# Selective-scan block with gated residual and top-6 routed feed-forward layer

A Trainium2 kernel in raw Bass, and a series of changes to it. Each change is traced through the code, then its result is given.

The kernel takes four batches of 256 positions through a convolution, a selective scan, a gated residual and normalisation, and a feed-forward layer of shared and routed experts cut into 24 pairs of hidden tiles. PE, ACT, DVE and Pool each run their own part of the same step lists: `HEAD` holds the opening work, `OPEN` the steps after it, and `THIS` and `NEXT` the steps of later batches that ride beside a batch's pairs. For each pair PE fills one of four `z` buffers, ACT applies Relu in place, DVE scales the result into `hg`, and PE's second layer follows `SKEW` = 3 pairs behind into `acc` (in the final batch its second half goes into `dA[0]`). `misc` is PSUM scratch shared by `xin`, `mean`, `var`, `logits`, `turn` and `ez3`, and `ez` is a second name for the convolution buffer `cv`. Counting semaphores raised by the producing instructions order all of this across engines.

## The inputs

The reference program's inputs, by name, type and shape:

~~~text
x: float32 [4, 256, 256]
ctx_1024: float32 [4, 256, 128]
L0_xattn_in_proj_w: float32 [256, 128]
L0_xattn_conv_w: float32 [256, 4]
L0_xattn_conv_b: float32 [256]
L0_xattn_x_proj_w: float32 [40, 256]
L0_xattn_dt_proj_w: float32 [256, 8]
L0_xattn_dt_proj_b: float32 [256]
L0_xattn_A_log: float32 [256, 16]
L0_xattn_D: float32 [256]
L0_ffn_sw1: float32 [2, 256, 176]
L0_ffn_sb1: float32 [2, 176]
L0_ffn_sw2: float32 [2, 176, 256]
L0_ffn_sb2: float32 [2, 256]
L0_ffn_rw1: float32 [32, 256, 176]
L0_ffn_rb1: float32 [32, 176]
L0_ffn_rw2: float32 [32, 176, 256]
L0_ffn_rb2: float32 [32, 256]
L0_ffn_router_w: float32 [256, 32]
L0_ffn_router_b: float32 [32]
~~~

## The kernel

This version passes the check below. Parts that the changes do not touch are left out, as marked.

~~~python
from contextlib import ExitStack
import concourse.bass as bass
from concourse import mybir
F32 = mybir.dt.float32
F32R = mybir.dt.float32r
BF16 = mybir.dt.bfloat16
ALU = mybir.AluOpType
ACT = mybir.ActivationFunctionType
AX = mybir.AxisListType
P = 128
B, L, DX = 4, 256, 256
DC_IN = 128
KD = DX // P
NS, DR, KC = 16, 8, 4
NR, NSH, HID, TOPK = 32, 2, 176, 6
NT_S = -(-NSH * HID // P)
NT_R = NR * HID // P
NT = NT_S + NT_R
PAIRS = [[0, 1], [2]] + [[t, t + 1] for t in range(NT_S, NT, 2)]
NP = len(PAIRS)
NPR = NT_R // 2
NC = NS // 2
GROW = 16
GEXP = P // GROW
NG = NR // GEXP
NPART = HID // GROW
NBC = 2 * NS
NXA = NBC + DR
EPS = 1e-5
LOWEST = -3.0e38
HUGE = 3.0e38
WCH = 4
NW = -(-NT // WCH)
WRING = 4
BRING = 4
PAR = {}
# ... lines 37 to 41 left out
NPAR = _at
NPAR_EARLY = PAR["cb"][1]
ZB = 4
SKEW = 3
RING = 6
B2_AT = 4
SINGLE0 = NP - NPR
BURING = 4
UNITS = [(("bu", _c, _k), max(2 * _c + _k - 1, 0)) for _c in range(NC) for _k in range(KD)]
for _c in range(NC):
    for _k in range(KD):
        _u = 2 * _c + _k
        UNITS += [(("decay", _c, _k), max(_u - 1, 0)), (("scan", _c, _k), _u),
                  (("prod", _c, _k), _u), (("fold", _c, _k), _u)]
ZGATE = [("stats", 2), ("rs1", 3), ("nb1", 4), ("zz", 5), ("ez1", 6), ("ez2", 7), ("ez3", 8), ("zmul", 10)]
BACK = [("yfold", 16), ("x1", 17), ("x1s", 18), ("mean", 19), ("centre", 19), ("sq", 19), ("sqs", 19), ("var", 20), ("r2", 20), ("norm", 20), ("logits", 21),
        ("xh", 21), ("xl", 21), ("top", 21), ("ex", 22), ("gates", 22), ("turn", 23)]
THIS = UNITS + ZGATE + BACK
NEXT = [("xin", 14), ("cv0", 15), (("taps", 1, KC), 16), ("econv", 17), ("uclip", 17), ("usig", 18), ("u", 19), ("xall", 20),
        ("dtl", 21), ("dt", 21), ("sp", 22), ("over", 22), ("delta", 23)]
BEHIND = ("var", "logits", "xall", "dt", "turn")
HEAD = [(("warm", None, 11), 0), ("xin", 0), (("warm", None, 16), 0), ("cv0", 0), (("taps", 1, KC), 0), (("warm", "conv_done", 6), 0), ("econv", 0), ("uclip", 0),
        (("warm", "uclip_done", 8), 0), ("usig", 0), ("w1h", 0), ("w1l", 0), (("warm", "usig_done", 4), 0), ("u", 0), ("stats", 0), ("xall", 0),
        ("dtl", 0), ("w1h", 0), ("w1l", 0), ("dt", 0), ("sp", 0), ("over", 0), ("rs1", 0), ("w1h", 0), ("delta", 0), ("nb1", 0)]
HEAD += [(("bu", 0, _k), 0) for _k in range(KD)]
for _c in range(NC):
    HEAD += [(("decay", _c, _k), 0) for _k in range(KD)]
    HEAD += [(("bu", _c + 1, _k), 0) for _k in range(KD)] if _c + 1 < NC else []
    HEAD += [("w1l", 0)] if _c in (1, 3, 5, 6, 7) else []
    HEAD += [(n, 0) for n in ((), (), ("zz",), ("ez1",), ("ez2",), ("ez3",), ("zmul",), ())[_c]]
    HEAD += [("w1h", 0)] if _c in (1, 2, 4, 5) else []
    HEAD += [("xin", 1), ("cv0", 1)] if _c == NC - 1 else []
    for _k in range(KD):
        HEAD += [(("scan", _c, _k), 0), (("prod", _c, _k), 0)]
    HEAD += [(("sum", _c - 1), 0)] if _c else []
HEAD += [("w1h", 0), ("w1l", 0), (("warm", None, 12), 0), (("sum", NC - 1), 0), ("w1h", 0), ("w1l", 0), ("w1h", 0), ("w1l", 0),
         (("taps", 1, 2), 1), (("warm", None, 22), 0), ("w1h", 0), ("x1", 0), ("mean", 0), (("warm", None, 13), 0), (("taps", 2, 3), 1),
         ("centre", 0), ("sq", 0), ("w1l", 0), (("taps", 3, KC), 1), ("var", 0), ("econv", 1), ("uclip", 1), ("r2", 0),
         (("warm", None, 31), 0), ("norm", 0), ("usig", 1), ("xh", 0), ("logits", 0), ("w1h", 0), ("w1l", 0), ("u", 1), ("xl", 0),
         ("top", 0), ("ex", 0), ("xall", 1), ("gates", 0), ("dtl", 1)]
OPEN = [[("dt", 1), ("sp", 1), ("over", 1), ("delta", 1)],
        [("spread", 0), ("turn", 0)],
        [("acc_free", 0)] +
        [(n, 1) for n in (("bu", 0, 0), ("decay", 0, 0), ("bu", 0, 1), ("decay", 0, 1), ("bu", 1, 0), ("scan", 0, 0), ("prod", 0, 0),
                          ("decay", 1, 0), ("bu", 1, 1), ("scan", 0, 1), ("prod", 0, 1), ("decay", 1, 1), ("scan", 1, 0),
                          ("prod", 1, 0), ("fold", 1, 0), "stats")]]
SPLIT = []
BIG = 2.0 ** 63
def xattn_ffn_kernel(nc: bass.Bass, xT_d, xr_d, ctx_d, par_d, small_d, w1_d, w2_d, bc_d, gates_d, out_d):
    ctx = ExitStack()
    with ctx:
        def sb(name, shape, dt=F32):
            return ctx.enter_context(nc.sbuf_tensor(name, shape, dt))
        def ps(name, shape, dt=F32):
            return ctx.enter_context(nc.psum_tensor(name, shape, dt))
        def sem(name):
            return ctx.enter_context(nc.semaphore(name))
# ... lines 99 to 105 left out
        with nc.sbuf_tensor("bt", [P, BRING, 2, L], F32) as bt, nc.sbuf_tensor("ct", [P, BRING, 2, L], F32) as ct:
# ... lines 107 to 111 left out
        def pv(name):
            return par[:, PAR[name][0]:PAR[name][1]]
# ... lines 114 to 132 left out
        delta = sb("delta", [P, KD, L])
        du = sb("du", [P, KD, L])
        sz = sb("sz", [P, KD, L])
        bu = sb("bu", [P, BURING, 2 * L])
        pr = sb("pr", [P, KD, 2 * L])
        ya = sb("ya", [P, KD, 2 * L])
        x1 = sb("x1", [P, 2, KD, L])
        dtl = xd[NBC:NXA, :]
        sp, ez = e1, cv
        y = pr[:, :, 0:L]
        xs, sq = ya[:, :, L:2 * L], y
        wide = ya[:, :, 0:L]
        x1s, sqs = ya[:, 0, 0:L], ya[:, 1, 0:L]
        r2, n1, n2 = pr[:, 0, L:2 * L], pr[:, 1, L:2 * L], pr[:, 0, 0:L]
        xh = sb("xh", [P, 2, KD, L], F32R)
        xl = sb("xl", [P, 2, KD, L], F32R)
        lg = sb("lg", [P, 2, NR + 2])
        m8 = sb("m8", [P, 2, 8])
        nm = sb("nm", [P, 2])
        sink = sb("sink", [P, 1])
        rep = sb("rep", [P, 2, NR + 2])
        ex = sb("ex", [P, 2, NR])
        mask = sb("mask", [P, 2, NR])
        em = sb("em", [P, 2, NR])
        sm = sb("sm", [P, 2])
# ... lines 158 to 172 left out
        ld_b = [sem(f"ld_b_{i}") for i in range(BRING)]
        ld_c = [sem(f"ld_c_{i}") for i in range(BRING)]
        ld_w2 = [sem(f"ld_w2_{i}") for i in range(RING)]
        ld_g = [sem(f"ld_g_{i}") for i in range(2)]
        w1h_done, w1l_done = sem("w1h_done"), sem("w1l_done")
        dve_front_step, dve_z_step, dve_back_step, dve_router_step = (sem(n) for n in ("dve_front_step", "dve_z_step",
                                                                                        "dve_back_step",
                                                                                        "dve_router_step"))
        act_front_step, act_z_step = sem("act_front_step"), sem("act_z_step")
        aexp_done, aneg_done, const_done = sem("aexp_done"), sem("aneg_done"), sem("const_done")
        names = ["xin_done", "conv_done", "econv_done", "u_done", "xall_done", "dtl_done", "bc_spilled", "dt_done", "abs_done", "wide_done", "half_done", "half_added", "spread_done",
                 "v_done", "sp_done", "delta_done", "zz_done", "ez_done", "zmul_done", "bu_done", "da_ready",
                 "scan_done", "prod_done", "y_folded", "x1_done", "x1_halved", "sq_halved", "xs_done", "mean_done", "sq_done", "xc_done", "var_done", "r2_done",
                 "xh_done", "xl_done", "logits_done", "nm_done", "ex_done", "g34_done", "turned", "gates_done",
                 "z_ready", "relu_done", "hg_done", "ot_done", "stored", "spilled", "lnvar_done", "aggr_done", "rs1_done", "nb1_done",
                 "cv0_done", "y_added", "uclip_done", "usig_done", "hh_done", "hl_done", "w2h_done", "w2l_done",
                 "l2_done", "ones_done"]
        S = {n: sem(n) for n in names}
        block = ctx.enter_context(nc.Block())
        def wait_w2(eng, b, p):
            eng.wait_ge(ld_w2[p % RING], b * (16 * NP // RING) + 16 * (p // RING + 1))
        def wait_bc(eng, ld, b, c):
            eng.wait_ge(ld[c % BRING], b * (16 * NC // BRING) + 16 * (c // BRING + 1))
        def flat(t):
            return t[:, :, :].rearrange("p a b -> p (a b)")
        class Steps:
            def __init__(self, eng, s, per):
                self.eng, self.s, self.n, self.per, self.base = eng, s, per, per, 0
            def start(self, b):
                assert self.n == self.per, self.n
                self.n, self.base = 0, b * self.per
            def did(self, ins):
                ins.then_inc(self.s, 1)
                self.n += 1
            def wait(self):
                self.eng.wait_ge(self.s, self.base + self.n)
            def then(self, ins):
                self.did(ins)
                self.wait()
        def run(eng, pair, step):
            def beside(b, p, this=True, later=True):
                return ([(n, b + 1) for n, at in THIS if this and at == p] +
                        [(n, b + 2) for n, at in NEXT if later and at == p])
# ... lines 216 to 230 left out
        def before(b, p, d):
            return (b, p - d) if p >= d else (b - 1, p - d + NP)
        def exists(b, p, d):
            return not (type(b) is int and b == 0 and p < d)
        def split(b, p):
            return p in SPLIT or (type(b) is int and b == B - 1)
        def nth_split(b, p):
            return b * len(SPLIT) + sum(split(b, q) for q in range(p + 1))
        def final_batch(b):
            return type(b) is int and b == B - 1
        def total(b, k):
            return dA[0][:, 0, :] if k and final_batch(b) else acc[:, k, :]
        def first(b):
            return type(b) is int and b == 0
        def xin(b):
            return z[ZB - 1] if type(b) is int and b == 1 else misc
        def newton(b):
            return (z[1][:, 0, :], z[2][:, 0, :]) if first(b) else (n1, n2)
        def products(b, c):
            return (pr, ya)[c % 2] if first(b) else (pr if c else ya)
        @block.sync
        def _(eng):
# ... lines 253 to 257 left out
            for b in range(2):
                eng.dma_start(x1[:, b], xT_d[:, :, b, :]).then_inc(ld_xT, 16)
            def load_w1(i):
                a, e = i * WCH, min(NT, (i + 1) * WCH)
                if i >= WRING:
                    eng.wait_ge(w1l_done, i - WRING + 1)
                eng.dma_start(stage[:, i % WRING, 0:(e - a) * KD * P].rearrange("p (t m) -> p t m", m=KD * P),
                              w1_d[:, a:e, :]).then_inc(ld_w1[i % WRING], 16)
            def spill_bc(b):
                eng.wait_ge(S["dtl_done"], b + 1)
                eng.dma_start(bc_d[b % 2], xd[0:NBC, :]).then_inc(S["bc_spilled"], 16)
            def load_bc(b, c):
                if b * NC + c >= BRING:
                    eng.wait_ge(S["prod_done"], (b * NC + c - BRING + 1) * KD)
                else:
                    eng.wait_ge(S["bc_spilled"], 16)
                if c == 0:
                    eng.wait_ge(S["bc_spilled"], 16 * b + 16)
                for row, dst, ld in ((2 * c, bt, ld_b), (NS + 2 * c, ct, ld_c)):
                    eng.dma_start(dst[:, c % BRING], bc_d[b % 2, row:row + 2, :].rearrange(
                        "(o n) l -> o n l", o=1).broadcast_to([P, 2, L])).then_inc(ld[c % BRING], 16)
            def load_w2(p):
                t, n = PAIRS[p][0], len(PAIRS[p])
                eng.dma_start(w2[:, p % RING, 0:n, :], w2_d[:, t:t + n, :]).then_inc(ld_w2[p % RING], 16)
            def load_xr(b):
                eng.dma_start(xr[:, b % 2], xr_d[:, b]).then_inc(ld_xr, 16)
            def store(b):
                eng.wait_ge(S["ot_done"], b + 2)
                eng.dma_start(out_d[:, :, b, :], x1[:, b % 2]).then_inc(S["stored"], 16)
            def next_w2(b, p):
                eng.wait_ge(S["l2_done"], b * NP + p + 1)
                load_w2((p + RING) % NP)
            def load_gates(b, half):
                for g in (2 * half, 2 * half + 1):
                    eng.dma_start(gt[:, g, :], gates_d[b % 2, g * GEXP:(g + 1) * GEXP, :].rearrange(
                        "(e o) l -> e o l", o=1).broadcast_to([GEXP, GROW, L])).then_inc(ld_g[half], 16)
# ... lines 294 to 318 left out
            for b in range(B):
# ... lines 320 to 322 left out
                if b:
                    eng.wait_ge(S["hg_done"], (b - 1) * NP + SINGLE0 + NPART)
                    load_gates(b, 0)
                    eng.wait_ge(S["hg_done"], b * NP)
                load_gates(b, 1)
                for p in range(NP):
# ... lines 329 to 340 left out
                    if p == SKEW + 4 and 0 < b < B - 1:
                        eng.wait_ge(S["stored"], 16 * b + 16)
                        eng.dma_start(x1[:, (b + 1) % 2], xT_d[:, :, b + 1, :]).then_inc(ld_xT, 16)
                    if p == 8 and b + 2 < B:
                        eng.wait_ge(S["zz_done"], b + 1)
# ... lines 346 to 355 left out
            eng.wait_ge(S["half_added"], 1)
            eng.dma_start(out_d[:, 0, B - 1, :], x1[:, (B - 1) % 2, 0, :]).then_inc(S["stored"], 16)
            eng.wait_ge(S["ot_done"], B + 1)
            eng.dma_start(out_d[:, 1, B - 1, :], x1[:, (B - 1) % 2, 1, :]).then_inc(S["stored"], 16)
            eng.wait_ge(S["stored"], 16 * (B + 2))
        @block.tensor
        def _(pe):
            def sum_states(c):
                for k in range(KD):
                    for j in range(2):
                        if j == 0:
                            pe.wait_ge(S["prod_done"], c * KD + k + 1)
                        mm = pe.matmul(acc[:, k, :], ident, (pr, ya)[c % 2][:, k, j * L:(j + 1) * L],
                                       start=c + k + j == 0, stop=c == NC - 1 and j == 1, skip_group_check=True)
                mm.then_inc(S["y_added"], 1)
            def step(name, b):
                if name[0] == "sum":
# ... lines 373 to 379 left out
                elif name == "xin":
                    if first(b):
                        pe.wait_ge(ld_early, 32)
                    else:
                        pe.wait_ge(ld_ctx, 16 * b)
                        if not (type(b) is int and b == 1):
                            pe.wait_ge(S["gates_done"], b - 1)
                            pe.wait_ge(S["zmul_done"], b)
                    for k in range(KD):
                        mm = pe.matmul(xin(b)[:, k, :], win[:, k * P:(k + 1) * P], ctxT[:, b % 2, :], start=True, stop=True)
                    mm.then_inc(S["xin_done"], 1)
                elif name == "xall":
                    if first(b):
                        pe.wait_ge(ld_par, 32)
                    else:
                        pe.wait_ge(S["prod_done"], b * NC * KD)
                    pe.wait_ge(S["u_done"], b + 1)
                    for k in range(KD):
                        mm = pe.matmul(xdt[0:NXA, 0, :], xall[:, k, :], u[:, k, :], start=k == 0, stop=k == KD - 1)
                    mm.then_inc(S["xall_done"], 1)
                elif name == "dt":
                    pe.wait_ge(S["dtl_done"], b + 1)
                    for k in range(KD):
                        mm = pe.matmul(xdt[:, k, :], dtw[:, k * P:(k + 1) * P], dtl, start=True, stop=True)
                    mm.then_inc(S["dt_done"], 1)
                elif name == "mean":
                    if first(b):
                        pe.wait_ge(const_done, 3)
                    if first(b):
                        pe.wait_ge(S["x1_done"], 1)
                        for k in range(KD):
                            mm = pe.matmul(misc[:, 0, :], meanw[:], x1[:, 0, k, :], start=k == 0, stop=k == KD - 1)
                    else:
                        pe.wait_ge(S["x1_halved"], b)
                        mm = pe.matmul(misc[:, 0, :], meanw[:], x1s, start=True, stop=True)
                    mm.then_inc(S["mean_done"], 1)
                elif name == "var":
                    if first(b):
                        pe.wait_ge(S["sq_done"], 1)
                        for k in range(KD):
                            mm = pe.matmul(misc[:, 0, :], meanw[:], sq[:, k, :], start=k == 0, stop=k == KD - 1)
                    else:
                        pe.wait_ge(S["sq_halved"], b)
                        mm = pe.matmul(misc[:, 0, :], meanw[:], sqs, start=True, stop=True)
                    mm.then_inc(S["var_done"], 1)
                elif name == "spread":
                    pe.wait_ge(S["wide_done"], 1)
                    for g in range(2):
                        for t in range(2):
                            mm = pe.matmul(acc[:, g, t * P:(t + 1) * P], wide[:, t, g * P:(g + 1) * P], ident,
                                           start=True, stop=True)
                    mm.then_inc(S["spread_done"], 1)
                elif name == "acc_free":
                    pe.wait_ge(ld_g[0], 32)
                elif name == "turn":
                    pe.wait_ge(S["g34_done"], b + 1)
                    for t in range(2):
                        mm = pe.matmul(misc[0:NR + NSH, 1, t * P:(t + 1) * P], g34[:, t, :], ident, start=True, stop=True)
                    mm.then_inc(S["turned"], 1)
                elif name == "logits":
                    pe.wait_ge(S["xs_done"], b + 1)
                    for t in range(2):
                        for k in range(KD):
                            mm = pe.matmul(misc[:, t, 0:NR], xs[:, k, t * P:(t + 1) * P], rw[:, k, :],
                                           start=k == 0, stop=k == KD - 1)
                    mm.then_inc(S["logits_done"], 1)
            def second_layer(b, p):
                if split(b, p):
                    pe.wait_ge(S["hl_done"], nth_split(b, p))
                    pe.wait_ge(S["w2l_done"], nth_split(b, p))
                else:
                    pe.wait_ge(S["hg_done"], b * NP + p + 1)
                    wait_w2(pe, b, p)
                if p == 0:
                    pe.wait_ge(S["ot_done"], b + 1)
                order = [(i, k) for i in range(len(PAIRS[p])) for k in range(KD)]
                if final_batch(b) and p == NP - 1:
                    order = [(i, k) for k in range(KD) for i in range(len(PAIRS[p]))]
                for i, k in order:
                        t = PAIRS[p][i]
                        one = slice(k * P, (k + 1) * P)
                        parts = [(w2[:, p % RING, i, one], hg[:, p % 4, i, :])]
                        if split(b, p):
                            lo, hi = w2l[:, p % 4, i, one], w2h[:, p % 4, i, one]
                            parts = [(lo, hh[:, p % SKEW, i, :]), (hi, hl[:, p % SKEW, i, :]),
                                     (hi, hh[:, p % SKEW, i, :])]
                        for n, (weights, h) in enumerate(parts):
                            last = p == NP - 1 and i + 1 == len(PAIRS[p]) and n + 1 == len(parts)
                            mm = pe.matmul(total(b, k), weights, h, start=t + n == 0 and (k == 0 or final_batch(b)), stop=last,
                                           skip_group_check=True)
                            if last and final_batch(b) and k == 0:
                                mm.then_inc(S["half_done"], 1)
                mm.then_inc(S["l2_done"], 1)
                if p == B2_AT:
                    for k in range(KD):
                        pe.matmul(total(b, k), b2x[:, k * P:(k + 1) * P], gT[:], start=False, stop=False,
                                  skip_group_check=True)
            def pair(b, p, beside):
                if p == 0:
                    pe.wait_ge(S["xl_done"], b + 1)
                if exists(b, p, ZB):
                    pe.wait_ge(S["hg_done"], b * NP + p - ZB + 1)
                for i, t in enumerate(PAIRS[p]):
                    if t % WCH == 0:
                        pe.wait_ge(w1l_done, t // WCH + 1)
                    for k in range(KD):
                        one = slice(k * P, (k + 1) * P)
                        xh_, xl_ = xh[:, b % 2, k, :], xl[:, b % 2, k, :]
                        pe.matmul(z[p % ZB][:, i, :], w1l[:, t, one], xh_, start=k == 0, stop=False)
                        pe.matmul(z[p % ZB][:, i, :], w1h[:, t, one], xl_, start=False, stop=False)
                        mm = pe.matmul(z[p % ZB][:, i, :], w1h[:, t, one], xh_, start=False, stop=k == KD - 1)
                mm.then_inc(S["z_ready"], 1)
                for name, at in beside:
                    if name not in BEHIND:
                        step(name, at)
                if exists(b, p, SKEW):
                    second_layer(*before(b, p, SKEW))
                for name, at in beside:
                    if name in BEHIND:
                        step(name, at)
# ... lines 500 to 503 left out
        def _(act):
# ... lines 505 to 507 left out
            def split_w1(n):
                for i in todo[:n]:
                    a, e = i * WCH, min(NT, (i + 1) * WCH)
                    act.wait_ge(ld_w1[i % WRING], 16 * (i // WRING + 1))
                    act.activation(w1h[:, a:e, :].rearrange("p t m -> p (t m)"), stage[:, i % WRING, 0:(e - a) * KD * P],
                                   ACT.Copy).then_inc(w1h_done, 1)
                del todo[:n]
            def step(name, b):
                if name == "cv0":
                    fr.start(b)
                    if first(b):
                        act.wait_ge(ld_early, 32)
                    else:
                        act.wait_ge(S["zmul_done" if type(b) is int and b == 1 else "ez_done"], b)
                    act.wait_ge(S["xin_done"], b + 1)
                    for k in range(KD):
                        ins = act.activation(cv[:, k, :], xin(b)[:, k, :], ACT.Identity, scale=cw[:, k, KC - 1:KC],
                                             bias=cb[:, k:k + 1])
                    ins.then_inc(S["cv0_done"], 1)
                elif name == "econv":
                    act.wait_ge(S["conv_done"], b + 1)
                    act.activation(e1[:], cv[:], ACT.Exp, scale=-1.0).then_inc(S["econv_done"], 1)
                elif name == "usig":
                    if first(b):
                        act.wait_ge(ld_par, 32)
                        act.activation(aneg[:], pv("alog"), ACT.Exp).then_inc(aexp_done, 1)
                    act.wait_ge(S["uclip_done"], b + 1)
                    fr.then(act.activation(e1[:], e1[:], ACT.Ln))
                    act.activation(e1[:], e1[:], ACT.Exp, scale=-1.0).then_inc(S["usig_done"], 1)
                elif name == "dtl":
                    act.wait_ge(S["xall_done"], b + 1)
# ... lines 539 to 550 left out
                elif name[0] == "decay":
                    c, k = name[1:]
                    if c:
                        act.wait_ge(S["prod_done"], (b * NC + c - 1) * KD + k + 1)
                    else:
                        act.wait_ge(S["delta_done"], b + 1)
# ... lines 557 to 567 left out
                elif name == "rs1":
                    zs.start(b)
                    act.wait_ge(S["aggr_done"], b + 1)
                    zs.then(act.activation(rs1[:], mv[:, :, 1], ACT.Ln, bias=epsc[:]))
                    act.activation(rs1[:], rs1[:], ACT.Exp, scale=-0.5).then_inc(S["rs1_done"], 1)
                elif name == "zz":
                    act.wait_ge(S["nb1_done"], b + 1)
                    for k in range(KD):
                        ins = act.activation(sz[:, k, :], xr[:, b % 2, k, :], ACT.Identity, scale=rs1[:, k:k + 1],
                                             bias=nb1[:, k:k + 1])
                    ins.then_inc(S["zz_done"], 1)
                elif name == "ez1":
                    act.wait_ge(S["zz_done"], b + 1)
                    act.wait_ge(S["u_done"], b + 1)
                    zs.did(act.activation(ez[:], sz[:], ACT.Exp, scale=-1.0))
                elif name == "ez2":
                    zs.wait()
                    zs.did(act.activation(ez[:], ez[:], ACT.Ln, bias=1.0))
                elif name == "ez3":
                    zs.wait()
                    act.activation(ez[:] if first(b) else misc[:], ez[:], ACT.Exp, scale=-1.0).then_inc(S["ez_done"], 1)
                elif name == "sq":
                    act.wait_ge(S["xc_done"], b + 1)
                    act.activation(sq, xc[:], ACT.Square).then_inc(S["sq_done"], 1)
                elif name == "r2":
                    act.wait_ge(S["var_done"], b + 1)
                    act.activation(r2, misc[:, 0, :], ACT.Ln, bias=epsc[:]).then_inc(S["lnvar_done"], 1)
                    act.wait_ge(S["lnvar_done"], b + 1)
                    act.activation(r2, r2, ACT.Exp, scale=-0.5).then_inc(S["r2_done"], 1)
                elif name == "xh":
                    act.wait_ge(S["xs_done"], b + 1)
                    act.activation(xh[:, b % 2], xs, ACT.Copy).then_inc(S["xh_done"], 1)
                elif name == "spread":
                    act.wait_ge(S["spread_done"], 1)
                    act.activation(gt[:, 0:2, :], acc[:], ACT.Copy).then_inc(ld_g[0], 32)
                elif name == "turn":
                    act.wait_ge(S["turned"], b + 1)
                    act.activation(gT[:], misc[0:NR + NSH, 1, :], ACT.Copy).then_inc(S["gates_done"], 1)
                elif name == "ex":
                    act.wait_ge(S["nm_done"], b + 1)
# ... lines 608 to 610 left out
            def pair(b, p, beside):
                act.wait_ge(S["z_ready"], b * NP + p + 1)
                for i, t in enumerate(PAIRS[p]):
                    ins = act.activation(z[p % ZB][:, i, :], z[p % ZB][:, i, :], ACT.Relu, bias=b1[:, t:t + 1])
                ins.then_inc(S["relu_done"], 1)
                if exists(b, p, 1) and split(*before(b, p, 1)):
                    upper_h(*before(b, p, 1))
                if split(b, p):
                    n = len(PAIRS[p])
                    wait_w2(act, b, p)
                    act.activation(w2h[:, p % 4, 0:n, :], w2[:, p % RING, 0:n, :], ACT.Copy).then_inc(S["w2h_done"], 1)
                for name, at in beside:
                    step(name, at)
            def upper_h(b, p):
                n = len(PAIRS[p])
                act.wait_ge(S["hg_done"], b * NP + p + 1)
                act.activation(hh[:, p % SKEW, 0:n], hg[:, p % 4, 0:n], ACT.Copy).then_inc(S["hh_done"], 1)
            run(act, pair, step)
            act.wait_ge(S["l2_done"], B * NP - SKEW)
            upper_h(B - 1, NP - 1)
        @block.vector
        def _(dve):
# ... lines 633 to 635 left out
            dve.memset(epsc[:], EPS).then_inc(const_done, 1)
            dve.memset(meanw[:], 1.0 / DX).then_inc(const_done, 1)
            dve.memset(zeros, 0.0).then_inc(const_done, 1)
            dve.memset(lg[:], LOWEST).then_inc(S["ot_done"], 1)
            dve.memset(g34[:], 1.0 / NSH).then_inc(S["stored"], 16)
            def step(name, b):
                if name[0] == "taps":
# ... lines 643 to 657 left out
                    if name[2] == KC:
                        ins.then_inc(S["conv_done"], 1)
                elif name == "uclip":
                    dve.wait_ge(S["econv_done"], b + 1)
                    dve.tensor_scalar(e1[:], e1[:], BIG, 1.0, ALU.min, ALU.add).then_inc(S["uclip_done"], 1)
                elif name == "u":
                    if first(b):
                        dve.wait_ge(ld_par, 32)
                        dve.wait_ge(aexp_done, 1)
                        dve.tensor_scalar(aneg[:], aneg[:], -1.0, None, ALU.mult).then_inc(aneg_done, 1)
                    dve.wait_ge(S["usig_done"], b + 1)
                    dve.tensor_tensor(u[:], cv[:], e1[:], ALU.mult).then_inc(S["u_done"], 1)
                elif name == "over":
# ... lines 671 to 678 left out
                elif name[0] == "scan":
# ... lines 680 to 683 left out
                    dve.tensor_tensor_scan(flat(dA[k]), flat(dA[k]), bu[:, (c * KD + k) % BURING, :], 0.0, ALU.mult,
                                           ALU.add).then_inc(S["scan_done"], 1)
                elif name[0] == "prod":
                    c, k = name[1:]
# ... lines 688 to 746 left out
                elif name == "top":
# ... lines 748 to 754 left out
                    own.wait()
                    dve.tensor_scalar(nm[:], m8[:, :, 0], -1.0, None, ALU.mult).then_inc(S["nm_done"], 1)
                elif name == "gates":
                    own.then(dve.memset(m8[:, :, TOPK:8], LOWEST))
# ... lines 759 to 776 left out
            def pair(b, p, beside):
                dve.wait_ge(S["relu_done"], b * NP + p + 1)
                n = len(PAIRS[p])
                if p >= SINGLE0:
                    half = (p - SINGLE0) // NPART
                    dve.wait_ge(ld_g[half], (b + 1) * 32)
                    ins = dve.tensor_tensor(hg[:, p % 4], z[p % ZB][:], gt[:, 2 * half:2 * half + 2, :], ALU.mult)
                else:
                    ins = dve.tensor_scalar(hg[:, p % 4, 0:n], z[p % ZB][:, 0:n, :], 1.0 / NSH, None, ALU.mult)
                ins.then_inc(S["hg_done"], 1)
                if exists(b, p, 1) and split(*before(b, p, 1)):
                    lower_h(*before(b, p, 1))
                if p == SKEW - 1 and exists(b, p, SKEW):
                    final(*before(b, p, SKEW)[:1])
                for name, at in beside:
                    step(name, at)
            def lower_h(b, p):
                n = len(PAIRS[p])
                dve.wait_ge(S["hh_done"], nth_split(b, p))
                dve.tensor_tensor(hl[:, p % SKEW, 0:n], hg[:, p % 4, 0:n], hh[:, p % SKEW, 0:n].bitcast(F32),
                                  ALU.subtract).then_inc(S["hl_done"], 1)
            def final(b):
                dve.wait_ge(S["l2_done"], b * NP + NP)
                dve.tensor_tensor(x1[:, b % 2], acc[:], x1[:, b % 2], ALU.add).then_inc(S["ot_done"], 1)
            run(dve, pair, step)
            dve.wait_ge(S["l2_done"], B * NP - SKEW)
            lower_h(B - 1, NP - 1)
            e = (B - 1) % 2
            dve.wait_ge(S["half_done"], 1)
            dve.tensor_tensor(x1[:, e, 0, :], total(B - 1, 0), x1[:, e, 0, :], ALU.add).then_inc(S["half_added"], 1)
            dve.wait_ge(S["l2_done"], B * NP)
            dve.tensor_tensor(x1[:, e, 1, :], total(B - 1, 1), x1[:, e, 1, :], ALU.add).then_inc(S["ot_done"], 1)
        @block.gpsimd
        def _(pool):
            todo = list(range(NW))
            def split_w1(n):
                for i in todo[:n]:
                    a, e = i * WCH, min(NT, (i + 1) * WCH)
                    pool.wait_ge(w1h_done, i + 1)
                    pool.tensor_tensor(w1l[:, a:e, :].rearrange("p t m -> p (t m)"),
                                       stage[:, i % WRING, 0:(e - a) * KD * P],
                                       w1h[:, a:e, :].rearrange("p t m -> p (t m)").bitcast(F32),
                                       ALU.subtract).then_inc(w1l_done, 1)
                del todo[:n]
            def step(name, b):
                if name == "w1l":
                    split_w1(1)
                elif name == "zmul" and first(b):
                    pool.wait_ge(S["ez_done"], 1)
                    pool.tensor_tensor(sz[:], sz[:], ez[:], ALU.mult).then_inc(S["zmul_done"], 1)
                elif name[0] == "bu":
                    c, k = name[1:]
                    r = (c * KD + k) % BURING
                    if c == 0:
                        pool.wait_ge(S["delta_done"], b + 1)
                    if c * KD + k >= BURING or not first(b):
                        pool.wait_ge(S["scan_done"], (b * NC + c) * KD + k + 1 - BURING)
                    wait_bc(pool, ld_b, b, c)
                    pool.tensor_tensor(bu[:, r, :].rearrange("p (j l) -> p j l", j=2), bt[:, c % BRING],
                                       du[:, k:k + 1, :].broadcast_to([P, 2, L]), ALU.mult).then_inc(S["bu_done"], 1)
                elif name[0] == "fold":
                    c, k = name[1:]
                    if c:
                        pool.wait_ge(S["prod_done"], (b * NC + c) * KD + k + 1)
                        if c > 1:
                            pool.wait_ge(S["y_folded"], ((b - 1) * NC + c - 2) * KD + k + 1)
                        pool.tensor_tensor(ya[:, k, :], ya[:, k, :], pr[:, k, :], ALU.add).then_inc(S["y_folded"], 1)
                elif name == "yfold":
                    for k in range(KD):
                        pool.wait_ge(S["y_folded"], ((b - 1) * NC + NC - 2) * KD + k + 1)
                        pool.tensor_tensor(y[:, k, :], ya[:, k, 0:L], ya[:, k, L:2 * L],
                                           ALU.add).then_inc(S["y_folded"], 1)
                elif name == "x1s":
                    pool.wait_ge(S["y_folded"], b * NC * KD)
                    pool.wait_ge(S["x1_done"], b + 1)
                    pool.tensor_tensor(x1s, x1[:, b % 2, 0, :], x1[:, b % 2, 1, :], ALU.add).then_inc(S["x1_halved"], 1)
                elif name == "sqs":
                    pool.wait_ge(S["sq_done"], b + 1)
                    pool.tensor_tensor(sqs, sq[:, 0, :], sq[:, 1, :], ALU.add).then_inc(S["sq_halved"], 1)
            def pair(b, p, beside):
                for name, at in beside:
                    step(name, at)
                if split(b, p):
                    n = len(PAIRS[p])
                    pool.wait_ge(S["w2h_done"], nth_split(b, p))
                    pool.tensor_tensor(w2l[:, p % 4, 0:n, :], w2[:, p % RING, 0:n, :],
                                       w2h[:, p % 4, 0:n, :].bitcast(F32), ALU.subtract).then_inc(S["w2l_done"], 1)
            run(pool, pair, step)
def kernel(**inputs):
    import numpy as np
    import concourse.bacc as bacc
    from concourse.bass_utils import run_bass_kernel_spmd
    def get(n):
        return np.asarray(inputs[n])
    def halves(a):
        return a.reshape((KD, P) + a.shape[1:]).swapaxes(0, 1)
# ... lines 873 to 893 left out
    def put(name, a):
        par[:, PAR[name][0]:PAR[name][1]] = a.reshape(P, -1)
# ... lines 896 to 921 left out
    args = [nc.dram_tensor(k, a.shape, mybir.dt.from_np(a.dtype), kind="ExternalInput").ap() for k, a in arrays.items()]
    out = nc.dram_tensor("out_0", (P, KD, B, L), F32, kind="ExternalOutput").ap()
    bc = nc.dram_tensor("bc", (2, 2 * NS, L), F32).ap()
    gates = nc.dram_tensor("gates", (2, NR, L), F32).ap()
# ... lines 926 to 930 left out
~~~

## The check

Each version is built for the chip and then run in the instruction-level simulator with its race detector on. The run must end, and the outputs must be finite and agree with the reference within bounds. A version can fail by a data race (a PSUM bank conflict among them), a semaphore race, a deadlock, NaN or inf, wrong values, a read of memory that it has not written, or a refusal by the build. The simulator fills memory that was never written with NaN and refuses most reads of bytes that still belong to an earlier tile.

## Change 1, to the kernel above

~~~diff
--- before.py
+++ after.py
@@ -54,12 +54,12 @@
         UNITS += [(("decay", _c, _k), max(_u - 1, 0)), (("scan", _c, _k), _u),
                   (("prod", _c, _k), _u), (("fold", _c, _k), _u)]
 ZGATE = [("stats", 2), ("rs1", 3), ("nb1", 4), ("zz", 5), ("ez1", 6), ("ez2", 7), ("ez3", 8), ("zmul", 10)]
-BACK = [("yfold", 16), ("x1", 17), ("x1s", 18), ("mean", 19), ("centre", 19), ("sq", 19), ("sqs", 19), ("var", 20), ("r2", 20), ("norm", 20), ("logits", 21),
+BACK = [("yfold", 16), ("x1", 17), ("mean", 18), ("centre", 19), ("sq", 19), ("var", 20), ("r2", 20), ("norm", 20), ("logits", 21),
         ("xh", 21), ("xl", 21), ("top", 21), ("ex", 22), ("gates", 22), ("turn", 23)]
 THIS = UNITS + ZGATE + BACK
 NEXT = [("xin", 14), ("cv0", 15), (("taps", 1, KC), 16), ("econv", 17), ("uclip", 17), ("usig", 18), ("u", 19), ("xall", 20),
         ("dtl", 21), ("dt", 21), ("sp", 22), ("over", 22), ("delta", 23)]
-BEHIND = ("var", "logits", "xall", "dt", "turn")
+BEHIND = ("mean", "logits", "xall", "dt", "turn")
 HEAD = [(("warm", None, 11), 0), ("xin", 0), (("warm", None, 16), 0), ("cv0", 0), (("taps", 1, KC), 0), (("warm", "conv_done", 6), 0), ("econv", 0), ("uclip", 0),
         (("warm", "uclip_done", 8), 0), ("usig", 0), ("w1h", 0), ("w1l", 0), (("warm", "usig_done", 4), 0), ("u", 0), ("stats", 0), ("xall", 0),
         ("dtl", 0), ("w1h", 0), ("w1l", 0), ("dt", 0), ("sp", 0), ("over", 0), ("rs1", 0), ("w1h", 0), ("delta", 0), ("nb1", 0)]
@@ -142,7 +142,6 @@
         y = pr[:, :, 0:L]
         xs, sq = ya[:, :, L:2 * L], y
         wide = ya[:, :, 0:L]
-        x1s, sqs = ya[:, 0, 0:L], ya[:, 1, 0:L]
         r2, n1, n2 = pr[:, 0, L:2 * L], pr[:, 1, L:2 * L], pr[:, 0, 0:L]
         xh = sb("xh", [P, 2, KD, L], F32R)
         xl = sb("xl", [P, 2, KD, L], F32R)
@@ -182,7 +181,7 @@
         aexp_done, aneg_done, const_done = sem("aexp_done"), sem("aneg_done"), sem("const_done")
         names = ["xin_done", "conv_done", "econv_done", "u_done", "xall_done", "dtl_done", "bc_spilled", "dt_done", "abs_done", "wide_done", "half_done", "half_added", "spread_done",
                  "v_done", "sp_done", "delta_done", "zz_done", "ez_done", "zmul_done", "bu_done", "da_ready",
-                 "scan_done", "prod_done", "y_folded", "x1_done", "x1_halved", "sq_halved", "xs_done", "mean_done", "sq_done", "xc_done", "var_done", "r2_done",
+                 "scan_done", "prod_done", "y_folded", "x1_done", "xs_done", "mean_done", "sq_done", "xc_done", "var_done", "r2_done",
                  "xh_done", "xl_done", "logits_done", "nm_done", "ex_done", "g34_done", "turned", "gates_done",
                  "z_ready", "relu_done", "hg_done", "ot_done", "stored", "spilled", "lnvar_done", "aggr_done", "rs1_done", "nb1_done",
                  "cv0_done", "y_added", "uclip_done", "usig_done", "hh_done", "hl_done", "w2h_done", "w2l_done",
@@ -405,22 +404,14 @@
                 elif name == "mean":
                     if first(b):
                         pe.wait_ge(const_done, 3)
-                    if first(b):
-                        pe.wait_ge(S["x1_done"], 1)
-                        for k in range(KD):
-                            mm = pe.matmul(misc[:, 0, :], meanw[:], x1[:, 0, k, :], start=k == 0, stop=k == KD - 1)
-                    else:
-                        pe.wait_ge(S["x1_halved"], b)
-                        mm = pe.matmul(misc[:, 0, :], meanw[:], x1s, start=True, stop=True)
+                    pe.wait_ge(S["x1_done"], b + 1)
+                    for k in range(KD):
+                        mm = pe.matmul(misc[:, 0, :], meanw[:], x1[:, b % 2, k, :], start=k == 0, stop=k == KD - 1)
                     mm.then_inc(S["mean_done"], 1)
                 elif name == "var":
-                    if first(b):
-                        pe.wait_ge(S["sq_done"], 1)
-                        for k in range(KD):
-                            mm = pe.matmul(misc[:, 0, :], meanw[:], sq[:, k, :], start=k == 0, stop=k == KD - 1)
-                    else:
-                        pe.wait_ge(S["sq_halved"], b)
-                        mm = pe.matmul(misc[:, 0, :], meanw[:], sqs, start=True, stop=True)
+                    pe.wait_ge(S["sq_done"], b + 1)
+                    for k in range(KD):
+                        mm = pe.matmul(misc[:, 0, :], meanw[:], sq[:, k, :], start=k == 0, stop=k == KD - 1)
                     mm.then_inc(S["var_done"], 1)
                 elif name == "spread":
                     pe.wait_ge(S["wide_done"], 1)
@@ -846,13 +837,6 @@
                         pool.wait_ge(S["y_folded"], ((b - 1) * NC + NC - 2) * KD + k + 1)
                         pool.tensor_tensor(y[:, k, :], ya[:, k, 0:L], ya[:, k, L:2 * L],
                                            ALU.add).then_inc(S["y_folded"], 1)
-                elif name == "x1s":
-                    pool.wait_ge(S["y_folded"], b * NC * KD)
-                    pool.wait_ge(S["x1_done"], b + 1)
-                    pool.tensor_tensor(x1s, x1[:, b % 2, 0, :], x1[:, b % 2, 1, :], ALU.add).then_inc(S["x1_halved"], 1)
-                elif name == "sqs":
-                    pool.wait_ge(S["sq_done"], b + 1)
-                    pool.tensor_tensor(sqs, sq[:, 0, :], sq[:, 1, :], ALU.add).then_inc(S["sq_halved"], 1)
             def pair(b, p, beside):
                 for name, at in beside:
                     step(name, at)
~~~

The Pool half-sums `x1s` and `sqs` are removed, so PE's `mean` and `var` accumulate both halves of `x1` and `sq` directly, with `mean` one pair earlier and behind the second layer, and `var` in front of it. Two things are to be checked: whether `misc[:, 0, :]` is free of earlier readers when `mean` writes it, and whether `var`'s wait on `sq_done` is met without PE's later work.

Beside the pairs of batch `b`, `xin` of batch `b + 2` writes `misc` at pair 14, after waits on `zmul_done` and `gates_done`, and `cv0` reads it on ACT at pair 15. `mean` of batch `b + 1` waits for `x1_done` at `b + 2`, and `x1` stands at pair 17. ACT's and DVE's `pair` both run a pair's steps behind that pair's Relu. The Trainium skill's PSUM page calls ScalarE's queue strict FIFO, so the Relu of pair 17 follows `cv0`. Being in `BEHIND`, `mean` also follows `second_layer(b, 15)` and its wait for `hg_done` at 24·b + 16, beyond the `zmul` of pair 10. The half of `misc` is free.

`var` stands at pair 20 and waits for `sq_done`. `sq` and `centre` stand at pair 19; `sq` waits for `xc_done`. They draw on PE's `z_ready` of pair 19 and on `mean` of pair 18, both issued before pair 20. `second_layer(b, 17)`, now behind `var`, feeds neither. The wait is met, and the mean has been used before `var` overwrites it.

Verdict: it passes the check.

Result: the version passed the check.

## Change 2, on top of change 1

This one passes the check and is taken as given; some later changes start from it.

~~~diff
--- before.py
+++ after.py
@@ -60,8 +60,8 @@
 NEXT = [("xin", 14), ("cv0", 15), (("taps", 1, KC), 16), ("econv", 17), ("uclip", 17), ("usig", 18), ("u", 19), ("xall", 20),
         ("dtl", 21), ("dt", 21), ("sp", 22), ("over", 22), ("delta", 23)]
 BEHIND = ("mean", "logits", "xall", "dt", "turn")
-HEAD = [(("warm", None, 11), 0), ("xin", 0), (("warm", None, 16), 0), ("cv0", 0), (("taps", 1, KC), 0), (("warm", "conv_done", 6), 0), ("econv", 0), ("uclip", 0),
-        (("warm", "uclip_done", 8), 0), ("usig", 0), ("w1h", 0), ("w1l", 0), (("warm", "usig_done", 4), 0), ("u", 0), ("stats", 0), ("xall", 0),
+HEAD = [(("warm", None, 11), 0), ("xin", 0), ("cv0", 0), (("taps", 1, KC), 0), (("warm", "conv_done", 6), 0), ("econv", 0), ("uclip", 0),
+        (("warm", "uclip_done", 6), 0), ("usig", 0), ("w1h", 0), ("w1l", 0), (("warm", "usig_done", 4), 0), ("u", 0), ("stats", 0), ("xall", 0),
         ("dtl", 0), ("w1h", 0), ("w1l", 0), ("dt", 0), ("sp", 0), ("over", 0), ("rs1", 0), ("w1h", 0), ("delta", 0), ("nb1", 0)]
 HEAD += [(("bu", 0, _k), 0) for _k in range(KD)]
 for _c in range(NC):
@@ -75,9 +75,9 @@
         HEAD += [(("scan", _c, _k), 0), (("prod", _c, _k), 0)]
     HEAD += [(("sum", _c - 1), 0)] if _c else []
 HEAD += [("w1h", 0), ("w1l", 0), (("warm", None, 12), 0), (("sum", NC - 1), 0), ("w1h", 0), ("w1l", 0), ("w1h", 0), ("w1l", 0),
-         (("taps", 1, 2), 1), (("warm", None, 22), 0), ("w1h", 0), ("x1", 0), ("mean", 0), (("warm", None, 13), 0), (("taps", 2, 3), 1),
+         (("taps", 1, 2), 1), (("warm", None, 14), 0), ("w1h", 0), ("x1", 0), ("mean", 0), (("warm", None, 8), 0), (("taps", 2, 3), 1),
          ("centre", 0), ("sq", 0), ("w1l", 0), (("taps", 3, KC), 1), ("var", 0), ("econv", 1), ("uclip", 1), ("r2", 0),
-         (("warm", None, 31), 0), ("norm", 0), ("usig", 1), ("xh", 0), ("logits", 0), ("w1h", 0), ("w1l", 0), ("u", 1), ("xl", 0),
+         (("warm", None, 24), 0), ("norm", 0), ("usig", 1), ("xh", 0), ("logits", 0), ("w1h", 0), ("w1l", 0), ("u", 1), ("xl", 0),
          ("top", 0), ("ex", 0), ("xall", 1), ("gates", 0), ("dtl", 1)]
 OPEN = [[("dt", 1), ("sp", 1), ("over", 1), ("delta", 1)],
         [("spread", 0), ("turn", 0)],
~~~

## Change 3, on top of change 1

~~~diff
--- before.py
+++ after.py
@@ -443,11 +443,8 @@
                     wait_w2(pe, b, p)
                 if p == 0:
                     pe.wait_ge(S["ot_done"], b + 1)
-                order = [(i, k) for i in range(len(PAIRS[p])) for k in range(KD)]
-                if final_batch(b) and p == NP - 1:
-                    order = [(i, k) for k in range(KD) for i in range(len(PAIRS[p]))]
-                for i, k in order:
-                        t = PAIRS[p][i]
+                for i, t in enumerate(PAIRS[p]):
+                    for k in range(KD):
                         one = slice(k * P, (k + 1) * P)
                         parts = [(w2[:, p % RING, i, one], hg[:, p % 4, i, :])]
                         if split(b, p):
~~~

The special loop order for the last pair of the final batch is removed, so `second_layer` always runs the tiles outside and `k` inside. Two things are to be checked: whether `half_done` is still incremented once, after every matmul into `total(b, 0)`, and whether the vector engine's read of `total(B - 1, 0)` shares no PSUM bank with PE matmuls still to run.

`NP` is 24 and the last pair holds two tiles. In the final batch `split` is true, so `parts` has three entries and the pair issues twelve matmuls. With `k` inside, the (i, k) order is (0,0), (0,1), (1,0), (1,1), three matmuls each. The increment under `if last and final_batch(b) and k == 0` sits on the third matmul of (1,0), the ninth of twelve. `last` needs p == 23, i == 1 and n == 2, so it fires once. The `b2x` matmuls went out at p == 4. The Trainium skill's TensorE page says matmuls complete in program order, so at the increment every matmul into `total(b, 0)` is done.

Three matmuls remain, all into `total(b, 1)`, which is `dA[0][:, 0, :]` in this batch. `total(B - 1, 0)` is `acc[:, 0, :]`; the two halves of `acc` are 2 × 256 × 4 = 2048 bytes, a whole bank, and `dA[0]` is another tensor. DVE's read of `acc` waits for `half_done`, and its read of `dA[0]` waits for `l2_done` at 96. Each output still adds tile 0 before tile 1.

Verdict: it passes the check.

Result: the version passed the check.

## Change 4, on top of change 2

~~~diff
--- before.py
+++ after.py
@@ -68,9 +68,10 @@
     HEAD += [(("decay", _c, _k), 0) for _k in range(KD)]
     HEAD += [(("bu", _c + 1, _k), 0) for _k in range(KD)] if _c + 1 < NC else []
     HEAD += [("w1l", 0)] if _c in (1, 3, 5, 6, 7) else []
-    HEAD += [(n, 0) for n in ((), (), ("zz",), ("ez1",), ("ez2",), ("ez3",), ("zmul",), ())[_c]]
+    HEAD += [(n, 0) for n in ((), (), ("zz",), ("ez1",), ("ez2",), ("ez3",), (), ())[_c]]
     HEAD += [("w1h", 0)] if _c in (1, 2, 4, 5) else []
-    HEAD += [("xin", 1), ("cv0", 1)] if _c == NC - 1 else []
+    HEAD += [("xin", 1), ("cv0", 1)] if _c == NC - 2 else []
+    HEAD += [("zmul", 0)] if _c == NC - 1 else []
     for _k in range(KD):
         HEAD += [(("scan", _c, _k), 0), (("prod", _c, _k), 0)]
     HEAD += [(("sum", _c - 1), 0)] if _c else []
~~~

In `HEAD`, `xin` and `cv0` of the second batch move one chunk earlier, and the first batch's `zmul` moves one chunk later, behind them. Two things are to be checked: whether Pool can reach `zmul` and raise `zmul_done` while the scalar engine is held in `cv0`, and whether `z[ZB - 1]` is free when the earlier `xin` writes it.

`cv0` of batch 1, now in chunk 6, waits for `zmul_done` at 1. Before `zmul` in chunk 7, Pool has `("bu", 7, 0)`, `("bu", 7, 1)` and two `w1l` entries. The `bu` steps wait for `scan_done` at 11 and 12, the scans of chunk 5, and for a `load_bc` that needs `prod_done` at 8. The `w1l` entries are the sixth and seventh, so they need `w1h_done` at 6 and 7; `HEAD` lists three `w1h` before the loop and four at chunks 1, 2, 4 and 5. `zmul` waits for `ez_done`, raised by `ez3` in chunk 5. All of ACT's share stands ahead of `cv0`, so Pool gets through while ACT is held.

`xin(1)` is `z[3]`. Among PE's steps, `xin` overtakes `("sum", 5)`, which waits for `prod_done` at 11 and 12 and writes `acc`; `newton` takes `z[1]` and `z[2]`. The read of `z[3]` is closed too: `("xall", 1)` makes PE wait for `u_done` at 2, `u` waits for `usig_done`, and `usig` follows `cv0` in ACT's FIFO.

Verdict: it passes the check.

Result: the version passed the check.

## Change 5, on top of change 2

~~~diff
--- before.py
+++ after.py
@@ -68,9 +68,10 @@
     HEAD += [(("decay", _c, _k), 0) for _k in range(KD)]
     HEAD += [(("bu", _c + 1, _k), 0) for _k in range(KD)] if _c + 1 < NC else []
     HEAD += [("w1l", 0)] if _c in (1, 3, 5, 6, 7) else []
-    HEAD += [(n, 0) for n in ((), (), ("zz",), ("ez1",), ("ez2",), ("ez3",), ("zmul",), ())[_c]]
+    HEAD += [(n, 0) for n in ((), (), ("zz",), ("ez1",), ("ez2",), ("ez3",), (), ())[_c]]
     HEAD += [("w1h", 0)] if _c in (1, 2, 4, 5) else []
-    HEAD += [("xin", 1), ("cv0", 1)] if _c == NC - 1 else []
+    HEAD += [("xin", 1), ("cv0", 1)] if _c == NC - 2 else []
+    HEAD += [("zmul", 0)] if _c == NC - 1 else []
     for _k in range(KD):
         HEAD += [(("scan", _c, _k), 0), (("prod", _c, _k), 0)]
     HEAD += [(("sum", _c - 1), 0)] if _c else []
@@ -81,7 +82,6 @@
          ("top", 0), ("ex", 0), ("xall", 1), ("gates", 0), ("dtl", 1)]
 OPEN = [[("dt", 1), ("sp", 1), ("over", 1), ("delta", 1)],
         [("spread", 0), ("turn", 0)],
-        [("acc_free", 0)] +
         [(n, 1) for n in (("bu", 0, 0), ("decay", 0, 0), ("bu", 0, 1), ("decay", 0, 1), ("bu", 1, 0), ("scan", 0, 0), ("prod", 0, 0),
                           ("decay", 1, 0), ("bu", 1, 1), ("scan", 0, 1), ("prod", 0, 1), ("decay", 1, 1), ("scan", 1, 0),
                           ("prod", 1, 0), ("fold", 1, 0), "stats")]]
@@ -443,6 +443,8 @@
                     wait_w2(pe, b, p)
                 if p == 0:
                     pe.wait_ge(S["ot_done"], b + 1)
+                    if first(b):
+                        pe.wait_ge(ld_g[0], 32)
                 order = [(i, k) for i in range(len(PAIRS[p])) for k in range(KD)]
                 if final_batch(b) and p == NP - 1:
                     order = [(i, k) for k in range(KD) for i in range(len(PAIRS[p]))]
@@ -509,7 +511,7 @@
                     if first(b):
                         act.wait_ge(ld_early, 32)
                     else:
-                        act.wait_ge(S["zmul_done" if type(b) is int and b == 1 else "ez_done"], b)
+                        act.wait_ge(S["ez_done"], b)
                     act.wait_ge(S["xin_done"], b + 1)
                     for k in range(KD):
                         ins = act.activation(cv[:, k, :], xin(b)[:, k, :], ACT.Identity, scale=cw[:, k, KC - 1:KC],
~~~

`xin` and `cv0` of the second batch move ahead of `zmul`, `cv0` of every batch after the first now waits on `ez_done`, and the `acc_free` wait moves into `second_layer`. Two things are to be checked: whether Pool's `zmul` has finished reading `ez` before `cv0` writes `cv`, and whether the `ld_g[0]` wait precedes every PE write to `acc` that follows the `spread` copy.

The line `sp, ez = e1, cv` makes `ez` and `cv` one buffer. Pool's first-batch `zmul` reads it in `pool.tensor_tensor(sz[:], sz[:], ez[:], ALU.mult)` and raises `zmul_done`. `HEAD` now holds `cv0` of batch 1 in chunk 6 and `zmul` in chunk 7, behind two `bu` and two `w1l` entries on Pool. `cv0` waits for `ez_done` at 1, which ACT's own `ez3` raised in chunk 5, and for `xin_done` at 2, which PE raises. Its neighbour `("decay", 6, 1)` waits for `prod_done` at 12, which reflects Pool only as far as the `bu` of chunk 5.

None of these counts Pool's `zmul`. ACT can therefore write batch 1's convolution term into `cv` before or during Pool's read of it as the gate: an unordered write after read on `cv`.

The other place does not hold. ACT's `spread` copy raises `ld_g[0]` by 32, but the wait for 32 stands under `first(b)`, which needs `b` to be the int 0, and `second_layer` at p == 0 of batch 0 is called with the `Fori` value; so PE does not wait for `ld_g[0]` ahead of its first matmul into `acc`. The race on `cv` remains, and batch 0's gate can be multiplied by convolution data.

Verdict: it fails with a data race.

Result: the version failed with a data race.

~~~text
RaceCondition: Single-core race (core 0)
WRITE(cv) without proper synchronization with prior op READ(cv) which is Pool instruction #29, but this WRITE is only synchronized with Pool instructions through #21.
Prior Instruction I-4389 :  PL TensorTensor wait:S[ez_done]>=1 out=[dt.float32@sz_set:[[512, 128], [1, 512]]] in=[dt.float32@sz_set:[[512, 128], [1, 512]], dt.float32@cv_set:[[512, 128], [1, 512]]] op=AluOpType.mult  update:S[zmul_done]++1
Current Instruction I-2479 : ACT Activation wait:S[xin_done]>=2 out=[dt.float32@cv_set:[[512, 128], [1, 256]]] in=[dt.float32@z3_set:[[512, 128], [1, 256]], dt.float32@par_set+264:[[909, 128], [1, 1]], dt.float32@par_set+259:[[909, 128], [1, 1]], 0] func=ActivationFunctionType.Identity 
~~~

## Change 6, on top of change 2

~~~diff
--- before.py
+++ after.py
@@ -576,7 +576,7 @@
                     zs.did(act.activation(ez[:], ez[:], ACT.Ln, bias=1.0))
                 elif name == "ez3":
                     zs.wait()
-                    act.activation(ez[:] if first(b) else misc[:], ez[:], ACT.Exp, scale=-1.0).then_inc(S["ez_done"], 1)
+                    act.activation(misc[:], ez[:], ACT.Exp, scale=-1.0).then_inc(S["ez_done"], 1)
                 elif name == "sq":
                     act.wait_ge(S["xc_done"], b + 1)
                     act.activation(sq, xc[:], ACT.Square).then_inc(S["sq_done"], 1)
~~~

`ez3` now writes its result to `misc` in every batch, where the first batch formerly wrote it in place to `ez`. Two things are to be checked: whether the `ez` that Pool's first-batch `zmul` multiplies into `sz` holds the gate's final value, and whether `misc` has no other reader or writer when the first batch's `ez3` writes it.

`ez1` writes exp(−sz) into `ez`, and `ez2` replaces it by ln(1 + exp(−sz)). `ez3` takes exp of minus that, which is sigmoid(sz). In the first batch Pool runs `pool.tensor_tensor(sz[:], sz[:], ez[:], ALU.mult)` after `ez_done` reaches 1. `ez3` still raises `ez_done`, but its result now goes to `misc`, so `ez` keeps what `ez2` left. Pool multiplies `sz` by ln(1 + exp(−sz)): at 0 the factor is 0.693 for 0.5, at 4 it is 0.018 for 0.982, at −4 it is 4.018 for 0.018. The order is sound and the operand is the wrong one.

`misc` was written by `xin` of batch 0 and read after `xin_done` by `cv0` and by DVE's taps; both reads are complete at `u_done`, for which `ez1` waits ahead of `ez3`. `xin` of batch 1 goes to `z[3]`. `misc` is a matmul target, hence PSUM, and the Trainium skill's PSUM page gives GpSimd no access there, so Pool's product cannot draw on it. The sigmoid in `misc` does not reach `sz`, and the gated values of batch 0 are wrong.

Verdict: it gives wrong values.

Result: the version gave wrong values.

~~~text
output 0 (4, 256, 256): relative error 4.320e-01 (under 2e-2 is asked for); farthest at (0, 85, 13): -53.51921463012695 for -3.952084541320801
~~~
